# A change to a kernel

A Trainium2 kernel in raw Bass. Each change is traced through the code before it is run; then its result is given, and at the end why.

## The inputs

From the reference program:

~~~python
kernel_name = 'mk_adj_resnorm_d2_adj_r2_271b53'
~~~

The reference program's inputs, by name, type and shape:

~~~text
x: float32 [8, 1024, 128]
adj: float32 [1024, 1024]
L0_gnn_others_weight: float32 [128, 128]
L0_gnn_self_weight: float32 [128, 128]
L0_gnn_att_weight: float32 [256, 1]
L1_gnn_w3_w: float32 [128, 256]
L1_gnn_w3_b: float32 [128]
L1_gnn_u3_w: float32 [128, 128]
L1_gnn_u3_b: float32 [128]
L1_gnn_w4_w: float32 [128, 256]
L1_gnn_w4_b: float32 [128]
L1_gnn_w5_w: float32 [128, 256]
L1_gnn_w5_b: float32 [128]
L1_gnn_u5_w: float32 [128, 128]
L1_gnn_u5_b: float32 [128]
~~~

## The kernel

This version passes the check below. Parts that the changes do not touch are left out, as marked.

~~~python
from contextlib import ExitStack
from concourse import mybir
F32 = mybir.dt.float32
F32R = mybir.dt.float32r
ALU = mybir.AluOpType
ACT = mybir.ActivationFunctionType
AX_X = mybir.AxisListType.X
P = 128
NEG_BIG = -9000000000000000.0
ALPHA = 0.1
EPS = 1e-5
STEPS = 5
def two_layers(nc, x, adj, others_w, self_w, att_w, w3, w3_b, u3, u3_b, w4, w4_b, w5, w5_b, u5, u5_b, out):
    B, N, D = x.shape
    assert D == P and N % (2 * P) == 0 and B % 2 == 0
    NT = N // P
    HT = NT // 2
    H = N // 2
    assert H * 4 == 2048
    PAIRS = B // 2
    with ExitStack() as top:
        def psum(name):
            return top.enter_context(nc.psum_tensor(name, [P, H], F32))
        def sem(name):
            return top.enter_context(nc.semaphore(name))
        def sb(name, shape, dt=F32, ctx=top):
            return ctx.enter_context(nc.sbuf_tensor(name, shape, dt))
# ... lines 28 to 37 left out
        with ExitStack() as l0:
            def sb0(name, shape, dt=F32):
                return sb(name, shape, dt, l0)
            adj_in = x1[:, 0:NT // 2 * 2, :, :].rearrange("p b t d -> p (b t d)")\
                .rearrange("p (t n) -> p t n", n=N)
            neg = sb0("neg", [P, NT, H])
            mask = sb0("mask", [P, NT, H], F32R)
            part = sb0("part", [P, NT, NT])
            deg = sb0("deg", [P, NT])
            hi_neg = sb0("hi_neg", [P, NT])
            empty = sb0("empty", [P, NT])
            w_in = sb0("w_in", [P, 3, 2 * D])
            u_in = sb0("u_in", [P, 2, D])
            gates = sb0("gates", [P, 5, D])
            wo = sb0("wo", [P, D])
            ws = sb0("ws", [P, D])
            woT = sb0("woT", [P, D])
            att = sb0("att", [P, 2])
            att_rep = sb0("att_rep", [P, 3, D])
            wa_row = sb0("wa_row", [P, 2 * D])
            wa_rep = sb0("wa_rep", [P, D])
            x_in = sb0("x_in", [P, 2, HT, 2, D])
            c_product = sb0("c_product", [P, HT, 2 * D])
            xT = sb0("xT", [P, 2, N])
            s_row = sb0("s_row", [P, N])
            v_row = sb0("v_row", [P, 2, 2, H])
            c_raw = sb0("c_raw", [P, HT])
            c_lr = sb0("c_lr", [P, 2, HT])
            c_col = sb0("c_col", [P, NT])
            logit = sb0("logit", [P, 4, H])
            prob = sb0("prob", [P, NT, H])
            mx = sb0("mx", [P, NT])
            nmx = sb0("nmx", [P, NT])
            wexp = sb0("wexp", [P, NT])
            table_in = sb0("table_in", [P, 1])
            dw = sb0("dw", [P, NT])
            ssum = sb0("ssum", [P, NT])
            rs = sb0("rs", [P, NT])
            hs = sb0("hs", [P, NT, D])
            g = sb0("g", [P, NT, D])
            g_hi = sb0("g_hi", [P, NT, D], F32R)
            g_lo = sb0("g_lo", [P, NT, D], F32R)
            yT = sb0("yT", [P, N])
            y = sb0("y", [P, 2, NT, D])
            ystat = sb0("ystat", [P, NT, 6])
            ymv = sb0("ymv", [P, 2, NT, 2])
            yc = sb0("yc", [P, NT, D])
            yve = sb0("yve", [P, 2, NT])
            yrs = sb0("yrs", [P, NT])
            bT, bH, bV, bO = bank[0:2], bank[2:4], bank[4:6], bank[6:8]
            turn_bank = (bO[0], bO[1], bH[0], bH[1])
            adj_loaded = [sem(f"adj_loaded_{i}") for i in range(NT)]
            first_loaded = sem("first_loaded")
            ws_loaded = sem("ws_loaded")
            gates_loaded = sem("gates_loaded")
            gates_summed = sem("gates_summed")
# ... lines 94 to 107 left out
            s_copied = sem("s_copied")
            c_step = sem("c_step")
            c_ready = sem("c_ready")
            v_ready = sem("v_ready")
            h_in_psum = sem("h_in_psum")
            logit_ready = sem("logit_ready")
            nmx_ready = sem("nmx_ready")
            dw_ready = sem("dw_ready")
            prob_ready = sem("prob_ready")
            prob_used = sem("prob_used")
            wexp_ready = sem("wexp_ready")
# ... lines 119 to 133 left out
            with nc.Block() as block:
                @block.sync
                def _(sp):
# ... lines 137 to 150 left out
                    with sp.Fori(0, PAIRS - 1) as k:
                        for s in range(2):
                            sp.wait_ge(c_step, 4 * k + 2 * s + 1)
                            sp.dma_start(x_in[:, s], x[2 * k + 2 + s].rearrange("(q p a) f -> p q a f", p=P, a=2))\
                              .then_inc(x_loaded[s], 16)
                @block.gpsimd
                def _(pool):
# ... lines 158 to 163 left out
                    def gate_sums():
# ... lines 165 to 167 left out
                        pool.tensor_copy(gates[:, U5, :], u_in[:, 1, :])
                        pool.tensor_tensor(gates[:, W34, :], left[:, 0, :], right[:, 0, :], ALU.add)
                        pool.tensor_tensor(gates[:, W4, :], left[:, 1, :], right[:, 1, :], ALU.add)
                        pool.tensor_tensor(gates[:, W5, :], left[:, 2, :], right[:, 2, :], ALU.add).then_inc(gates_summed, 1)
                        pool.wait_ge(gates_summed, 1)
                        pool.tensor_tensor(gates[:, W34, :], gates[:, W34, :], gates[:, W4, :], ALU.subtract)\
                           .then_inc(gates_summed, 1)
                        pool.tensor_tensor(bias[:, 0:2], bias_in[:, 0:2], bias_in[:, 3:4].broadcast_to([P, 2]), ALU.add)
                        pool.tensor_tensor(bias[:, 2:3], bias_in[:, 2:3], bias_in[:, 4:5], ALU.add)
                    def split_g(b):
                        for half in range(2):
                            t = slice(half * HT, half * HT + HT)
                            pool.wait_ge(hs_ready, 2 * b + half + 1)
                            pool.wait_ge(wexp_ready, 2 * b + half + 1)
                            pool.tensor_tensor(g[:, t, :], hs[:, t, :],
                                               wexp[:, t].unsqueeze(2).broadcast_to([P, HT, D]), ALU.mult)\
                                .then_inc(g_ready, 1)
                        for half in range(2):
                            t = slice(half * HT, half * HT + HT)
                            pool.wait_ge(ghi_ready, 2 * b + half + 1)
                            pool.tensor_tensor(g_lo[:, t, :], g[:, t, :], g_hi[:, t, :].bitcast(F32), ALU.subtract)\
                                .then_inc(glo_ready, 1)
                    def norm(b, s):
                        pool.wait_ge(ymv_ready, b + 1)
                        pool.tensor_tensor(yc[:], y[:, s, :, :], ymv[:, s, :, 0:1].broadcast_to([P, NT, D]),
                                           ALU.subtract).then_inc(yc_ready, 1)
                        pool.wait_ge(yve_ready, b + 1)
                        pool.tensor_tensor(yrs[:], yve[:, s, :], minus_half[:], ALU.pow).then_inc(yrs_ready, 1)
                        pool.wait_ge(yrs_ready, b + 1)
                        pool.tensor_tensor(x1[:, b, :, :], yc[:], yrs[:].unsqueeze(2).broadcast_to([P, NT, D]),
                                           ALU.mult).then_inc(x1_ready, 1)
                        pool.wait_ge(x1_ready, b + 1)
                    gate_sums()
# ... lines 201 to 206 left out
                    norm(B - 2, 0)
                @block.scalar
                def _(act):
                    act.sem_inc(y_copied, 2)
                    def copy_x(b, s, first=False):
                        for half in range(2):
                            act.wait_ge(xT_in_psum, 2 * b + half + 1)
                            if not first:
                                act.wait_ge(yT_ready, 2 * b + half - 3)
                            act.activation(xT[:, s, half * H:half * H + H].rearrange("f (q p a) -> f q a p", p=P, a=2),
                                           bT[half][:].rearrange("f (q a p) -> f q a p", p=P, a=2), ACT.Identity)\
                               .then_inc(xT_copied, 1)
                    def copy_adjacency(ns):
                        for n in ns:
                            it, half = n // 2, n % 2
                            act.wait_ge(adj_turned, n + 1)
                            act.activation(adjT[:, half * HT:half * HT + HT, it * P:(it + 1) * P],
                                           turn_bank[n % 4][:].rearrange("p (t i) -> p t i", i=P), ACT.Identity)\
                               .then_inc(adjT_copied, 1)
                    def copy_rows(b):
                        for half in range(2):
                            act.wait_ge(s_in_psum, 2 * b + half + 1)
                            act.activation(s_row[:, half * H:half * H + H], bV[half][:], ACT.Identity)\
                               .then_inc(s_copied, 1)
                    def exponentials(b, first=False):
                        for half in range(2):
                            if not first:
                                act.wait_ge(nmx_ready, NT + 2 * (b - 1) + half + 1)
                                act.wait_ge(prob_used, 2 * b + half - 1)
                            for q in range(HT):
                                jt = half * HT + q
                                if first:
                                    act.wait_ge(nmx_ready, jt + 1)
                                act.activation(prob[:, jt, :], logit[:, q, :], ACT.Exp, bias=nmx[:, jt:jt + 1],
                                               accum_out=ssum[:, jt:jt + 1]).then_inc(prob_ready, 1)
                            act.wait_ge(dw_ready, 2 * b + half + 1)
                            act.activation(wexp[:, half * HT:half * HT + HT], dw[:, half * HT:half * HT + HT],
                                           ACT.Exp).then_inc(wexp_ready, 1)
                    def round_g(b):
                        for half in range(2):
                            t = slice(half * HT, half * HT + HT)
                            act.wait_ge(g_ready, 2 * b + half + 1)
                            act.activation(g_hi[:, t, :], g[:, t, :], ACT.Identity).then_inc(ghi_ready, 1)
                    def copy_y(b, dst):
                        for half in range(2):
                            act.wait_ge(y_in_psum, 2 * b + half + 1)
                            act.activation(dst[:, half * HT:half * HT + HT, :].rearrange("p t d -> p (t d)"),
                                           bO[half][:], ACT.Identity).then_inc(y_copied, 1)
                    copy_x(0, 0, first=True)
                    copy_adjacency(range(0, 2))
                    copy_rows(0)
                    copy_adjacency(range(2, 2 * NT))
                    copy_x(1, 1, first=True)
                    act.wait_ge(v_ready, 2)
                    copy_rows(1)
                    exponentials(0, first=True)
                    round_g(0)
                    with act.Fori(0, PAIRS - 1) as k:
                        for s in range(2):
                            b = 2 * k + s
# ... lines 267 to 278 left out
                def _(dve):
                    dve.wait_ge(first_loaded, 48)
                    dve.wait_ge(const_ready, 4)
                    dve.tensor_tensor(rs[:, 0:1], att[:, 0:1], att[:, 1:2], ALU.add).then_inc(setup_dve, 1)
                    for i in range(2):
                        dve.tensor_scalar(att_rep[:, i, :], att_rep[:, i, :], att[:, i:i + 1], None, ALU.mult)
                    dve.wait_ge(setup_dve, 1)
                    dve.tensor_scalar(att_rep[:, 2, :], att_rep[:, 2, :], rs[:, 0:1], None, ALU.mult)\
                       .then_inc(setup_dve, 1)
                    dve.wait_ge(setup_pe, 1)
                    dve.tensor_copy(woT[:], bank[4][:, 0:D]).then_inc(setup_dve, 1)
                    dve.wait_ge(setup_pe, 2)
                    dve.tensor_copy(wa_rep[:], bank[7][:, 2 * D:3 * D])
                    dve.tensor_copy(wa_row[:], bank[7][:, 0:2 * D]).then_inc(setup_dve, 1)
                    def gate_parts():
                        dve.wait_ge(gates_pe, 1)
                        dve.tensor_copy(gate_hi[:, 0:4, :].rearrange("p a d -> p (a d)"), bank[5][:]).then_inc(gates_split, 1)
                        dve.tensor_copy(gate_hi[:, 4, :], bank[4][:, 0:D]).then_inc(gates_split, 1)
                        dve.wait_ge(gates_split, 2)
                        dve.tensor_tensor(gate_lo[:, 0:4, :].rearrange("p a d -> p (a d)"), bank[5][:],
                                          gate_hi[:, 0:4, :].rearrange("p a d -> p (a d)").bitcast(F32), ALU.subtract)
                        dve.tensor_tensor(gate_lo[:, 4, :], bank[4][:, 0:D], gate_hi[:, 4, :].bitcast(F32),
                                          ALU.subtract).then_inc(gates_split, 1)
                    def v_rows(b, s):
                        dve.wait_ge(s_copied, 2 * b + 2)
                        for t in range(2):
                            dve.scalar_tensor_tensor(out=v_row[:, s, t, :], in0=s_row[:, t:N:2], scalar=ALPHA,
                                                     in1=s_row[:, t:N:2], op0=ALU.mult, op1=ALU.max)\
                               .then_inc(v_ready, 1)
                    def c_logits(b, s):
                        dve.wait_ge(xT_in_psum, 2 * b + 2)
                        dve.nop(nofuse=True)
                        for q in range(HT):
                            i = dve.tensor_tensor_reduce(c_product[:, q, :], x_in[:, s, q].rearrange("p a f -> p (a f)"),
                                                         wa_row[:], 1.0, 0.0, ALU.mult, ALU.add, c_raw[:, q:q + 1])
                        i.then_inc(c_step, 1)
                        dve.wait_ge(c_step, 2 * b + 1)
                        dve.scalar_tensor_tensor(out=c_lr[:, s, :], in0=c_raw[:], scalar=ALPHA, in1=c_raw[:],
                                                 op0=ALU.mult, op1=ALU.max).then_inc(c_step, 1)
                        dve.wait_ge(c_step, 2 * b + 2)
                    def rows(b, s):
                        c_logits(b, s)
                        v_rows(b, s)
                    def first_logits(half):
                        t = slice(half * HT, half * HT + HT)
                        dve.tensor_tensor(c_col[:, t], c_lr[:, 0, :], hi_neg[:, t], ALU.add).then_inc(c_ready, 1)
                        dve.wait_ge(c_ready, half + 1)
                        def minus_max(jt):
                            dve.wait_ge(logit_ready, jt + 1)
                            dve.tensor_scalar(nmx[:, jt:jt + 1], mx[:, jt:jt + 1], -1.0, None, ALU.mult)\
                               .then_inc(nmx_ready, 1)
                        for q in range(HT):
                            jt = half * HT + q
                            if half:
                                dve.wait_ge(prob_ready, q + 1)
                            dve.tensor_tensor_reduce(logit[:, q, :], v_row[:, 0, half, :], neg[:, jt, :],
                                                     1.0, c_col[:, jt:jt + 1], ALU.add, ALU.max,
                                                     mx[:, jt:jt + 1]).then_inc(logit_ready, 1)
                            if q:
                                minus_max(jt - 1)
                        minus_max(jt)
                        dve.tensor_tensor(dw[:, t], c_col[:, t], mx[:, t], ALU.subtract).then_inc(dw_ready, 1)
                    def logits(b, s, half):
                        t = slice(half * HT, half * HT + HT)
                        dve.wait_ge(c_step, 2 * b + 2)
                        dve.tensor_tensor(c_col[:, t], c_lr[:, s, :], hi_neg[:, t], ALU.add).then_inc(c_ready, 1)
                        dve.wait_ge(c_ready, 2 * b + half + 1)
                        for q in range(HT):
                            jt = half * HT + q
                            dve.wait_ge(prob_ready, NT * b + HT * half + q - HT + 1)
                            dve.nop(nofuse=True)
                            dve.tensor_tensor_reduce(logit[:, q, :], v_row[:, s, half, :], neg[:, jt, :],
                                                     1.0, c_col[:, jt:jt + 1], ALU.add, ALU.max,
                                                     mx[:, jt:jt + 1]).then_inc(logit_ready, 1)
                        dve.wait_ge(logit_ready, NT * b + HT * half + HT)
                        dve.tensor_scalar(nmx[:, t], mx[:, t], -1.0, None, ALU.mult).then_inc(nmx_ready, 1)
                        dve.tensor_tensor(dw[:, t], c_col[:, t], mx[:, t], ALU.subtract)\
                           .then_inc(dw_ready, 1)
                    def scale(b):
                        for half in range(2):
                            t = slice(half * HT, half * HT + HT)
                            dve.wait_ge(wexp_ready, 2 * b + half + 1)
                            dve.tensor_tensor(rs[:, t], wexp[:, t], deg[:, t], ALU.mult).then_inc(s_step, 1)
                            dve.wait_ge(s_step, 6 * b + 3 * half + 1)
                            dve.tensor_tensor(rs[:, t], rs[:, t], ssum[:, t], ALU.add).then_inc(s_step, 1)
                            dve.wait_ge(s_step, 6 * b + 3 * half + 2)
                            dve.reciprocal(rs[:, t], rs[:, t]).then_inc(s_step, 1)
                            dve.wait_ge(s_step, 6 * b + 3 * half + 3)
                            dve.wait_ge(h_in_psum, 2 * b + half + 1)
                            dve.tensor_tensor(hs[:, t, :], bH[half][:].rearrange("p (t d) -> p t d", d=D),
                                              rs[:, t].unsqueeze(2).broadcast_to([P, HT, D]), ALU.mult)\
                               .then_inc(hs_ready, 1)
                    def residual(b, s, half):
                        c = slice(half * H, half * H + H)
                        if half == 0:
                            dve.wait_ge(prob_used, 2 * b + 2)
                        else:
                            dve.wait_ge(o_in_psum, b + 1)
                        dve.tensor_tensor(yT[:, c], bO[half][:], xT[:, s, c], ALU.add).then_inc(yT_ready, 1)
                    def moments(b, s):
                        for half in range(2):
                            dve.wait_ge(y_copied, 2 * b + half + 3)
                            for q in range(HT):
                                t = half * HT + q
                                i = dve.bn_stats(ystat[:, t, :], y[:, s, t, :])
                            i.then_inc(ystat_ready, 1)
                        dve.wait_ge(ystat_ready, 2 * b + 2)
                        dve.nop(nofuse=True)
                        for t in range(NT):
                            i = dve.bn_aggr(ymv[:, s, t, :], ystat[:, t, :])
                        i.then_inc(ymv_ready, 1)
                        dve.wait_ge(ymv_ready, b + 1)
                        dve.tensor_scalar(yve[:, s, :], ymv[:, s, :, 1], EPS, None, ALU.add).then_inc(yve_ready, 1)
                    c_logits(0, 0)
                    for n in range(2 * NT):
                        it, half = n // 2, n % 2
                        t = slice(half * HT, half * HT + HT)
                        block_ = adjT[:, t, it * P:(it + 1) * P].bitcast(F32)
                        if n == NT:
                            v_rows(0, 0)
                        dve.wait_ge(adjT_copied, n + 1)
                        if it < HT:
                            dve.tensor_scalar(neg[:, t, it * P:(it + 1) * P], block_, 0.0, NEG_BIG, ALU.is_le, ALU.mult)
                        i = dve.tensor_reduce(part[:, it, t], block_, AX_X, ALU.max if it < HT else ALU.add)
                    i.then_inc(dve_reduced, 1)
                    dve.wait_ge(dve_reduced, 1)
                    dve.tensor_reduce(deg[:], part[:, HT:NT, :].rearrange("p i j -> p j i"), AX_X, ALU.add)\
                       .then_inc(degree_step, 1)
                    dve.tensor_reduce(empty[:], part[:, 0:HT, :].rearrange("p i j -> p j i"), AX_X, ALU.max)\
                       .then_inc(degree_step, 1)
                    dve.wait_ge(degree_step, 1)
                    dve.tensor_scalar(hi_neg[:], deg[:], 0.0, NEG_BIG, ALU.is_le, ALU.mult).then_inc(degree_step, 1)
                    dve.wait_ge(degree_step, 3)
                    first_logits(0)
                    dve.tensor_tensor(empty[:], empty[:], deg[:], ALU.max).then_inc(degree_step, 1)
                    dve.wait_ge(degree_step, 4)
                    dve.tensor_scalar(empty[:], empty[:], 0.0, None, ALU.is_le).then_inc(degree_step, 1)
                    dve.wait_ge(degree_step, 5)
                    dve.scalar_tensor_tensor(out=deg[:], in0=empty[:], scalar=float(H), in1=deg[:],
                                             op0=ALU.mult, op1=ALU.max)
                    first_logits(1)
                    scale(0)
                    rows(1, 1)
                    gate_parts()
                    for jt in range(NT):
                        dve.tensor_scalar(mask[:, jt, :], adjT[:, jt, H:N].bitcast(F32), 0.0, empty[:, jt:jt + 1],
                                          ALU.is_gt, ALU.max).then_inc(mask_ready, 1)
                    with dve.Fori(0, PAIRS - 1) as k:
                        for s in range(2):
                            b = 2 * k + s
                            logits(b + 1, 1 - s, 0)
                            logits(b + 1, 1 - s, 1)
                            residual(b, s, 0)
                            residual(b, s, 1)
                            scale(b + 1)
                            moments(b, s)
                            rows(b + 2, s)
                    logits(B - 1, 1, 0)
                    logits(B - 1, 1, 1)
                    residual(B - 2, 0, 0)
                    residual(B - 2, 0, 1)
                    scale(B - 1)
                    moments(B - 2, 0)
                    residual(B - 1, 1, 0)
                    residual(B - 1, 1, 1)
                @block.tensor
                def _(pe):
                    pe.wait_ge(const_ready, 4)
# ... lines 447 to 449 left out
                    for i in range(2):
                        pe.matmul(bank[7][:, i * D:(i + 1) * D], att_rep[:, i, :], woT[:], start=True, stop=True)
                    pe.matmul(bank[7][:, 2 * D:3 * D], woT[:], att_rep[:, 2, :], start=True, stop=True)\
                      .then_inc(setup_pe, 1)
                    pe.wait_ge(setup_dve, 4)
                    def turn_x(b, s, first=False):
                        pe.wait_ge(x_loaded[s], 8 * (b - s) + 16)
                        if not first:
                            pe.wait_ge(xT_copied, 2 * b)
                        for half in range(2):
                            for q in range(HT):
                                i = pe.transpose(bT[half][:, q * P:(q + 1) * P],
                                                 x_in[:, s, half * (HT // 2) + q // 2, q % 2, :], ident[:])
                            i.then_inc(xT_in_psum, 1)
                    def rows(b, s, first=False):
                        for half in range(2):
                            pe.wait_ge(xT_copied, 2 * b + half + 1)
                            if half == 0 and not first:
                                pe.wait_ge(s_copied, 2 * b)
                            pe.matmul(bV[half][:], wa_rep[:], xT[:, s, half * H:half * H + H], start=True, stop=True)\
                              .then_inc(s_in_psum, 1)
                    def turn_adjacency(ns):
                        for n in ns:
                            it, half = n // 2, n % 2
                            if half == 0:
                                pe.wait_ge(adj_loaded[it], 16)
                            if n >= 4:
                                pe.wait_ge(adjT_copied, n - 3)
                            for q in range(HT):
                                at = (half * HT + q) * P
                                i = pe.transpose(turn_bank[n % 4][:, q * P:(q + 1) * P], adj_in[:, it, at:at + P],
                                                 ident[:])
                            i.then_inc(adj_turned, 1)
                    def project(b, s, first=False):
                        for half in range(2):
                            if not first:
                                pe.wait_ge(hs_ready, 2 * b + half - 1)
                            for q in range(HT):
                                at = (half * HT + q) * P
                                i = pe.matmul(bH[half][:, q * D:(q + 1) * D], xT[:, s, at:at + P], wo[:],
                                              start=True, stop=True)
                            i.then_inc(h_in_psum, 1)
                    def attend(b, s):
                        pe.wait_ge(y_copied, 2 * b + 2)
                        for half in range(2):
                            pe.matmul(bO[half][:], ws[:], xT[:, s, half * H:half * H + H], start=True, stop=False)
                        for jt in range(NT):
                            if jt % HT == 0:
                                pe.wait_ge(hs_ready, 2 * b + jt // HT + 1)
                            i = pe.matmul(bO[0][:], hs[:, jt, :], prob[:, jt, :], start=False, stop=(jt == NT - 1))
                            if jt % HT == HT - 1:
                                i.then_inc(prob_used, 1)
                        for jt in range(NT):
                            if jt % HT == 0:
                                pe.wait_ge(glo_ready, 2 * b + jt // HT + 1)
                                pe.wait_ge(mask_ready, jt + HT)
                            pe.matmul(bO[1][:], g_hi[:, jt, :], mask[:, jt, :], start=False, stop=False)
                            i = pe.matmul(bO[1][:], g_lo[:, jt, :], mask[:, jt, :], start=False, stop=(jt == NT - 1))
                        i.then_inc(o_in_psum, 1)
                    def turn_back(b):
                        for half in range(2):
                            pe.wait_ge(yT_ready, 2 * b + half + 1)
                            for q in range(HT):
                                at = (half * HT + q) * P
                                i = pe.transpose(bO[half][:, q * P:(q + 1) * P], yT[:, at:at + P], ident[:])
                            i.then_inc(y_in_psum, 1)
                    turn_x(0, 0, first=True)
                    turn_adjacency(range(0, 2))
                    rows(0, 0, first=True)
                    turn_adjacency(range(2, 2 * NT))
                    turn_x(1, 1)
                    pe.wait_ge(adjT_copied, 2 * NT)
                    project(0, 0, first=True)
                    rows(1, 1)
                    pe.wait_ge(gates_summed, 2)
# ... lines 525 to 543 left out
        UNITS = range(4)
        with ExitStack() as l1:
            def sb1(name, shape, dt=F32):
                return sb(name, shape, dt, l1)
# ... lines 548 to 571 left out
            def per_unit(name):
                return [sem(f"{name}_{'AB'[u // 2]}{u % 2}") for u in UNITS]
# ... lines 574 to 614 left out
            def count(u, pair):
                return 4 * pair + (2, 3, 0, 1)[u] + 1
            def last_bank(u):
                return (bM if u // 2 == Bs else bC)[u % 2]
            def half_cols(u):
                return slice((u % 2) * H, (u % 2) * H + H)
            def half_tiles(u):
                return slice((u % 2) * HT, (u % 2) * HT + HT)
            def flat(ap):
                return ap.rearrange("p t d -> p (t d)")
            def rounds(eng, body, close):
                with eng.Fori(0, PAIRS - 1) as pair:
                    with eng.Fori(1, STEPS) as step:
                        body(pair * STEPS + step, pair * (STEPS - 1) + step)
                    close(pair, pair * STEPS + STEPS, True)
                with eng.Fori(1, STEPS) as step:
                    body(step + (PAIRS - 1) * STEPS, step + (PAIRS - 1) * (STEPS - 1))
                close(PAIRS - 1, PAIRS * STEPS, False)
            with nc.Block() as block:
                @block.sync
                def _(sp):
                    def store(pair, units):
                        for u in units:
                            sp.wait_ge(normal, count(u, pair))
                            sp.dma_start(out[2 * pair + u // 2].rearrange("(t p) f -> p t f", p=P)[:, half_tiles(u), :],
                                         y[u][:]).then_inc(stored, 16)
# ... lines 641 to 651 left out
                def _(pool):
                    def split_hT(u, n):
                        c, s = half_cols(u), u // 2
                        pool.wait_ge(h_done[u], n)
                        pool.nop(nofuse=True)
                        pool.tensor_scalar(hT_hi[s][:, c], hT[s][:, c], 1.0, 1.0, ALU.mult, ALU.mult).then_inc(hT_hi_done[u], 1)
                        pool.wait_ge(hT_hi_done[u], n)
                        pool.tensor_tensor(hT_lo[s][:, c], hT[s][:, c], hT_hi[s][:, c].bitcast(F32), ALU.subtract)\
                            .then_inc(hT_lo_done[u], 1)
                    def centre(u, pair):
                        pool.wait_ge(ymv_done, count(u, pair))
                        pool.tensor_tensor(y[u][:], y[u][:], ymv[:, u, :, 0:1].broadcast_to([P, HT, D]), ALU.subtract)\
                            .then_inc(centred, 1)
                    def normalise(u, pair):
                        pool.wait_ge(ve_done, count(u, pair))
                        pool.tensor_tensor(yrs[:, u, :], yve[:, u, :], minus_half[:, 0:HT], ALU.pow).then_inc(rs_done, 1)
                        pool.wait_ge(rs_done, count(u, pair))
                        pool.tensor_tensor(y[u][:], y[u][:], yrs[:, u, :].unsqueeze(2).broadcast_to([P, HT, D]),
                                           ALU.mult).then_inc(normal, 1)
                    def deviation(u, pair):
                        pool.wait_ge(ve_done, count(u, pair))
                        pool.tensor_tensor(yrs[:, u, :], yve[:, u, :], minus_half[:, 0:HT], ALU.pow).then_inc(rs_done, 1)
                        pool.wait_ge(rs_done, count(u, pair))
                        pool.tensor_tensor(shift[:, u, :], minus_mean[:, u, :], yrs[:, u, :], ALU.mult)\
                            .then_inc(shift_done, 1)
                    def finish_layer0():
                        last = x1[:, B - 1, :, :]
                        pool.wait_ge(mv0_done, 1)
                        pool.tensor_tensor(last, last, mv0[:, :, 0:1].broadcast_to([P, NT, D]), ALU.subtract)\
                            .then_inc(centred0, 1)
                        pool.wait_ge(ve0_done, 1)
                        pool.tensor_tensor(rs0[:], ve0[:], minus_half[:], ALU.pow).then_inc(rs0_done, 1)
                        pool.wait_ge(centred0, 1)
                        pool.wait_ge(rs0_done, 1)
                        pool.tensor_tensor(last, last, rs0[:].unsqueeze(2).broadcast_to([P, NT, D]), ALU.mult)\
                            .then_inc(x1_complete, 1)
                    def start(u, b, n):
                        t = half_tiles(u)
                        pool.wait_ge(hN_hi_done[u], n)
                        pool.tensor_tensor(hN_lo[u // 2][:, t, :], x1[:, b, t, :], hN_hi[u // 2][:, t, :].bitcast(F32),
                                           ALU.subtract).then_inc(hN_lo_done[u], 1)
                    def body(n, turns):
                        for u in (2, 3, 0, 1):
                            split_hT(u, n + 1)
# ... lines 696 to 721 left out
                    def round_m(u, n):
                        act.wait_ge(m_done[u], n)
                        act.activation(m_hi[u][:], bM[u % 2][:], ACT.Identity).then_inc(m_hi_done[u], 1)
                    def reset_gate(u, n):
                        act.wait_ge(r_in_psum[u], n)
                        act.activation(r[u][:], bG[u % 2][:], ACT.Sigmoid, bias=bias[:, 1:2]).then_inc(r_done[u], 1)
                    def update_gate(u, n):
                        act.wait_ge(z_in_psum[u], n)
                        act.activation(z[u][:], bG[u % 2][:], ACT.Sigmoid, bias=bias[:, 0:1]).then_inc(z_done[u], 1)
                    def round_rh(u, n):
                        act.wait_ge(rh_done[u], n)
                        act.activation(rh_hi[u][:], r[u][:], ACT.Identity).then_inc(rh_hi_done[u], 1)
                    def candidate(u, n):
                        act.wait_ge(cand_in_psum[u], n)
                        act.activation(cand[u][:], bC[u % 2][:], ACT.Tanh, bias=bias[:, 2:3]).then_inc(cand_done[u], 1)
                    def round_h(u, turns):
                        act.wait_ge(turned[u], turns)
                        act.activation(flat(hN_hi[u // 2][:, half_tiles(u), :]), bX[u % 2][:], ACT.Identity)\
                           .then_inc(hN_hi_done[u], 1)
                    def start(u, b):
                        t = half_tiles(u)
                        act.activation(hN_hi[u // 2][:, t, :], x1[:, b, t, :], ACT.Identity).then_inc(hN_hi_done[u], 1)
                    def first_h(u, pair):
                        act.wait_ge(first_turned, count(u, pair))
                        act.activation(hT[u // 2][:, half_cols(u)], bX[u % 2][:], ACT.Identity).then_inc(h_done[u], 1)
# ... lines 747 to 807 left out
                    def normalise(u, pair, k):
                        act.wait_ge(shift_done, k + 1)
                        for q in range(HT):
                            i = act.activation(y[u][:, q, :], y[u][:, q, :], ACT.Identity, bias=shift[:, u, q:q + 1],
                                               scale=yrs[:, u, q:q + 1])
                        i.then_inc(normal, 1)
# ... lines 814 to 825 left out
                def _(dve):
                    def rest_of_m(u, n):
                        dve.wait_ge(m_hi_done[u], n)
                        dve.tensor_tensor(m_lo[u][:], bM[u % 2][:], m_hi[u][:].bitcast(F32), ALU.subtract)\
                           .then_inc(m_lo_done[u], 1)
                    def reset_h(u, n):
                        dve.wait_ge(r_done[u], n)
                        dve.tensor_tensor(r[u][:], r[u][:], hT[u // 2][:, half_cols(u)], ALU.mult).then_inc(rh_done[u], 1)
                    def round_rh(u, n):
                        dve.wait_ge(rh_done[u], n)
                        dve.tensor_copy(rh_hi[u][:], r[u][:]).then_inc(rh_hi_done[u], 1)
                    def rest_of_rh(u, n):
                        dve.wait_ge(rh_hi_done[u], n)
                        dve.tensor_tensor(rh_lo[u][:], r[u][:], rh_hi[u][:].bitcast(F32), ALU.subtract)\
                           .then_inc(rh_lo_done[u], 1)
                    def difference(u, n):
                        dve.wait_ge(cand_done[u], n)
                        dve.tensor_tensor(cand[u][:], cand[u][:], hT[u // 2][:, half_cols(u)], ALU.subtract)\
                           .then_inc(diff_done[u], 1)
                    def gated(u, n):
                        dve.wait_ge(diff_done[u], n)
                        dve.tensor_tensor(cand[u][:], cand[u][:], z[u][:], ALU.mult).then_inc(zdiff_done[u], 1)
                    def new_h(u, n, final=False):
                        h = hT[u // 2][:, half_cols(u)]
                        dve.wait_ge(zdiff_done[u], n)
                        if final:
                            dve.tensor_tensor(cand[u][:], cand[u][:], h, ALU.add).then_inc(last_h, 1)
                        else:
                            dve.tensor_tensor(h, cand[u][:], h, ALU.add).then_inc(h_done[u], 1)
                    def middle(n, final=False, next_b=None):
                        reset_h(2, n)
                        round_rh(2, n)
# ... lines 858 to 873 left out
                        for u in (0, 1):
                            rest_of_rh(u, n)
                    def last_part(n, final=False):
                        for u in (0, 1):
                            difference(u, n)
                        for u in (0, 1):
                            gated(u, n)
                        for u in (0, 1):
                            new_h(u, n, final)
                    def rest_of_h(u, n):
                        dve.wait_ge(hN_hi_done[u], n + 1)
                        t = half_tiles(u)
                        dve.tensor_tensor(flat(hN_lo[u // 2][:, t, :]), bX[u % 2][:],
                                          flat(hN_hi[u // 2][:, t, :]).bitcast(F32), ALU.subtract)\
                           .then_inc(hN_lo_done[u], 1)
                    def bring(u, b):
                        dve.tensor_copy(r[u][:], flat(x1[:, b, half_tiles(u), :])).then_inc(first_here, 1)
                    def residual(u, b, pair):
                        dve.wait_ge(last_turned, count(u, pair))
                        dve.wait_ge(y_free, pair + 1)
                        dve.tensor_tensor(y[u][:], last_bank(u)[:].rearrange("p (t d) -> p t d", d=D),
                                          x1[:, b, half_tiles(u), :], ALU.add).then_inc(y_done, 1)
                    def moments(us, pair):
                        for u in us:
# ... lines 898 to 907 left out
                        for u in us:
                            dve.wait_ge(ymv_done, count(u, pair))
                            dve.tensor_scalar(minus_mean[:, u, :], ymv[:, u, :, 0], -1.0, None, ALU.mult)
                            dve.tensor_scalar(yve[:, u, :], ymv[:, u, :, 1], EPS, None, ALU.add).then_inc(ve_done, 1)
                    def body(n, turns):
                        for u in (0, 1):
                            rest_of_m(u, n)
                        middle(n)
                        rest_of_h(2, n)
                        rest_of_h(3, n)
                        last_part(n)
                        rest_of_m(2, n + 1)
                        rest_of_h(0, n)
                        rest_of_h(1, n)
                        rest_of_m(3, n + 1)
# ... lines 923 to 959 left out
                    for u in (2, 3):
                        t = half_tiles(u)
                        dve.wait_ge(hN_hi_done[u], 1)
                        dve.tensor_tensor(hN_lo[1][:, t, :], x1[:, 1, t, :], hN_hi[1][:, t, :].bitcast(F32),
                                          ALU.subtract).then_inc(hN_lo_done[u], 1)
                    for u in (0, 1):
                        bring(u, 0)
# ... lines 967 to 973 left out
                    dve.wait_ge(mv0_done, 1)
                    dve.tensor_scalar(ve0[:], mv0[:, :, 1], EPS, None, ALU.add).then_inc(ve0_done, 1)
                    rest_of_m(2, 1)
                    rest_of_m(3, 1)
                    rounds(dve, body, close)
                @block.tensor
                def _(pe):
                    def adjacency(u, n, k0, k1):
                        s, dst = u // 2, bM[u % 2][:]
                        for k in range(k0, k1):
                            part, jt = (hN_hi, k) if k < NT else (hN_lo, k - NT)
                            if jt % HT == 0 and u % 2 == 0:
                                done = hN_hi_done if k < NT else hN_lo_done
                                pe.wait_ge(done[2 * s + jt // HT], n)
                            i = pe.matmul(dst, part[s][:, jt, :], adjT[:, jt, half_cols(u)],
                                          start=(k == 0), stop=(k == 2 * NT - 1))
                        if k1 == 2 * NT:
                            i.then_inc(m_done[u], 1)
                    def product(dst, gate, hi, lo, first=False, last=False, onto=False, lo_ready=None):
                        pe.matmul(dst, gate_hi[:, gate, :], hi, start=first, stop=False, skip_group_check=onto)
                        pe.matmul(dst, gate_lo[:, gate, :], hi, start=False, stop=False, skip_group_check=onto)
                        if lo_ready:
                            pe.wait_ge(*lo_ready)
                        return pe.matmul(dst, gate_hi[:, gate, :], lo, start=False, stop=last, skip_group_check=onto)
                    def reset_sum(u, n):
                        c, s = half_cols(u), u // 2
                        pe.wait_ge(hT_lo_done[u], n)
                        product(bG[u % 2][:], U3, hT_hi[s][:, c], hT_lo[s][:, c], first=True)
                        pe.wait_ge(m_lo_done[u], n)
                        product(bG[u % 2][:], W4, m_hi[u][:], m_lo[u][:], last=True).then_inc(r_in_psum[u], 1)
                    def update_sum(u, n):
                        pe.wait_ge(r_done[u], n)
                        product(bG[u % 2][:], W34, m_hi[u][:], m_lo[u][:], last=True, onto=True).then_inc(z_in_psum[u], 1)
                    def candidate_m(u):
                        product(bC[u % 2][:], W5, m_hi[u][:], m_lo[u][:], first=True)
                    def candidate_h(u, n):
                        pe.wait_ge(rh_hi_done[u], n)
                        product(bC[u % 2][:], U5, rh_hi[u][:], rh_lo[u][:], last=True,
                                lo_ready=(rh_lo_done[u], n)).then_inc(cand_in_psum[u], 1)
                    def turn(src, dst):
                        for q in range(HT):
                            i = pe.transpose(dst[:, q * P:(q + 1) * P], src[:, q * P:(q + 1) * P], ident[:])
                        return i
                    def turn_h(u, n):
                        pe.wait_ge(h_done[u], n + 1)
                        turn(hT[u // 2][:, half_cols(u)], bX[u % 2]).then_inc(turned[u], 1)
                    def turn_last(u, pair):
                        pe.wait_ge(last_h, count(u, pair))
                        turn(cand[u][:], last_bank(u)).then_inc(last_turned, 1)
                    def turn_first(u, pair):
                        pe.wait_ge(first_here, count(u, pair))
                        turn(r[u][:], bX[u % 2]).then_inc(first_turned, 1)
# ... lines 1026 to 1093 left out
_INS = ['x', 'adj', 'L0_gnn_others_weight', 'L0_gnn_self_weight', 'L0_gnn_att_weight', 'L1_gnn_w3_w', 'L1_gnn_w3_b',
        'L1_gnn_u3_w', 'L1_gnn_u3_b', 'L1_gnn_w4_w', 'L1_gnn_w4_b', 'L1_gnn_w5_w', 'L1_gnn_w5_b', 'L1_gnn_u5_w',
        'L1_gnn_u5_b']
def kernel(**inputs):
# ... lines 1098 to 1103 left out
    for name in _INS:
        a = _np.ascontiguousarray(inputs[name])
        arrays[f"in_{name}_dram"] = a
        args.append(nc.dram_tensor(f"in_{name}_dram", a.shape, _mybir.dt.from_np(a.dtype), kind="ExternalInput").ap())
    out = nc.dram_tensor("out_0_dram", inputs["x"].shape, _mybir.dt.float32, kind="ExternalOutput").ap()
# ... lines 1109 to 1112 left out
~~~

## The check

Each version is built for the chip and then run in the instruction-level simulator with its race detector on. The run must end, and the outputs must be finite and agree with the reference within bounds. A version can fail by a data race, a semaphore race, a deadlock, NaN or inf, wrong values, a read of memory that it has not written, or a refusal by the build. The simulator fills memory that was never written with NaN and refuses most reads of bytes that still belong to an earlier tile.

## Change 1, to the kernel above

~~~diff
--- before.py
+++ after.py
@@ -62,8 +62,8 @@
             s_row = sb0("s_row", [P, N])
             v_row = sb0("v_row", [P, 2, 2, H])
             c_raw = sb0("c_raw", [P, HT])
-            c_lr = sb0("c_lr", [P, 2, HT])
-            c_col = sb0("c_col", [P, NT])
+            c_lr = sb0("c_lr", [P, HT])
+            c_col = sb0("c_col", [P, 2, 2, HT])
             logit = sb0("logit", [P, 4, H])
             prob = sb0("prob", [P, NT, H])
             mx = sb0("mx", [P, NT])
@@ -231,12 +231,10 @@
                     def exponentials(b, first=False):
                         for half in range(2):
                             if not first:
-                                act.wait_ge(nmx_ready, NT + 2 * (b - 1) + half + 1)
                                 act.wait_ge(prob_used, 2 * b + half - 1)
                             for q in range(HT):
                                 jt = half * HT + q
-                                if first:
-                                    act.wait_ge(nmx_ready, jt + 1)
+                                act.wait_ge(nmx_ready, NT * b + jt + 1)
                                 act.activation(prob[:, jt, :], logit[:, q, :], ACT.Exp, bias=nmx[:, jt:jt + 1],
                                                accum_out=ssum[:, jt:jt + 1]).then_inc(prob_ready, 1)
                             act.wait_ge(dw_ready, 2 * b + half + 1)
@@ -313,47 +311,38 @@
                                                          wa_row[:], 1.0, 0.0, ALU.mult, ALU.add, c_raw[:, q:q + 1])
                         i.then_inc(c_step, 1)
                         dve.wait_ge(c_step, 2 * b + 1)
-                        dve.scalar_tensor_tensor(out=c_lr[:, s, :], in0=c_raw[:], scalar=ALPHA, in1=c_raw[:],
+                        dve.scalar_tensor_tensor(out=c_lr[:], in0=c_raw[:], scalar=ALPHA, in1=c_raw[:],
                                                  op0=ALU.mult, op1=ALU.max).then_inc(c_step, 1)
                         dve.wait_ge(c_step, 2 * b + 2)
                     def rows(b, s):
                         c_logits(b, s)
+                        c_column(b, s)
                         v_rows(b, s)
-                    def first_logits(half):
-                        t = slice(half * HT, half * HT + HT)
-                        dve.tensor_tensor(c_col[:, t], c_lr[:, 0, :], hi_neg[:, t], ALU.add).then_inc(c_ready, 1)
-                        dve.wait_ge(c_ready, half + 1)
-                        def minus_max(jt):
-                            dve.wait_ge(logit_ready, jt + 1)
+                    def c_column(b, s):
+                        dve.tensor_tensor(c_col[:, s], c_lr[:].unsqueeze(1).broadcast_to([P, 2, HT]),
+                                          hi_neg[:].rearrange("p (a q) -> p a q", q=HT), ALU.add).then_inc(c_ready, 1)
+                    def logits(b, s, half, first=False):
+                        def minus_max(q):
+                            jt = half * HT + q
+                            dve.wait_ge(logit_ready, NT * b + jt + 1)
                             dve.tensor_scalar(nmx[:, jt:jt + 1], mx[:, jt:jt + 1], -1.0, None, ALU.mult)\
                                .then_inc(nmx_ready, 1)
                         for q in range(HT):
                             jt = half * HT + q
-                            if half:
-                                dve.wait_ge(prob_ready, q + 1)
-                            dve.tensor_tensor_reduce(logit[:, q, :], v_row[:, 0, half, :], neg[:, jt, :],
-                                                     1.0, c_col[:, jt:jt + 1], ALU.add, ALU.max,
+                            if q == 0:
+                                dve.wait_ge(c_ready, b + 1)
+                                dve.wait_ge(v_ready, 2 * b + 2)
+                            if half or not first:
+                                dve.wait_ge(prob_ready, NT * b + jt - HT + 1)
+                            dve.nop(nofuse=True)
+                            dve.tensor_tensor_reduce(logit[:, q, :], v_row[:, s, half, :], neg[:, jt, :],
+                                                     1.0, c_col[:, s, half, q:q + 1], ALU.add, ALU.max,
                                                      mx[:, jt:jt + 1]).then_inc(logit_ready, 1)
                             if q:
-                                minus_max(jt - 1)
-                        minus_max(jt)
-                        dve.tensor_tensor(dw[:, t], c_col[:, t], mx[:, t], ALU.subtract).then_inc(dw_ready, 1)
-                    def logits(b, s, half):
+                                minus_max(q - 1)
+                        minus_max(HT - 1)
                         t = slice(half * HT, half * HT + HT)
-                        dve.wait_ge(c_step, 2 * b + 2)
-                        dve.tensor_tensor(c_col[:, t], c_lr[:, s, :], hi_neg[:, t], ALU.add).then_inc(c_ready, 1)
-                        dve.wait_ge(c_ready, 2 * b + half + 1)
-                        for q in range(HT):
-                            jt = half * HT + q
-                            dve.wait_ge(prob_ready, NT * b + HT * half + q - HT + 1)
-                            dve.nop(nofuse=True)
-                            dve.tensor_tensor_reduce(logit[:, q, :], v_row[:, s, half, :], neg[:, jt, :],
-                                                     1.0, c_col[:, jt:jt + 1], ALU.add, ALU.max,
-                                                     mx[:, jt:jt + 1]).then_inc(logit_ready, 1)
-                        dve.wait_ge(logit_ready, NT * b + HT * half + HT)
-                        dve.tensor_scalar(nmx[:, t], mx[:, t], -1.0, None, ALU.mult).then_inc(nmx_ready, 1)
-                        dve.tensor_tensor(dw[:, t], c_col[:, t], mx[:, t], ALU.subtract)\
-                           .then_inc(dw_ready, 1)
+                        dve.tensor_tensor(dw[:, t], c_col[:, s, half, :], mx[:, t], ALU.subtract).then_inc(dw_ready, 1)
                     def scale(b):
                         for half in range(2):
                             t = slice(half * HT, half * HT + HT)
@@ -409,14 +398,15 @@
                     dve.wait_ge(degree_step, 1)
                     dve.tensor_scalar(hi_neg[:], deg[:], 0.0, NEG_BIG, ALU.is_le, ALU.mult).then_inc(degree_step, 1)
                     dve.wait_ge(degree_step, 3)
-                    first_logits(0)
+                    c_column(0, 0)
+                    logits(0, 0, 0, first=True)
                     dve.tensor_tensor(empty[:], empty[:], deg[:], ALU.max).then_inc(degree_step, 1)
                     dve.wait_ge(degree_step, 4)
                     dve.tensor_scalar(empty[:], empty[:], 0.0, None, ALU.is_le).then_inc(degree_step, 1)
                     dve.wait_ge(degree_step, 5)
                     dve.scalar_tensor_tensor(out=deg[:], in0=empty[:], scalar=float(H), in1=deg[:],
                                              op0=ALU.mult, op1=ALU.max)
-                    first_logits(1)
+                    logits(0, 0, 1, first=True)
                     scale(0)
                     rows(1, 1)
                     gate_parts()
~~~

### Trace

1. Hunks in order.
- Allocation: `c_lr` shrinks from [P, 2, HT] to [P, HT]. `c_col` grows from [P, NT] to [P, 2, 2, HT].
- ScalarE `exponentials`: the per-half wait on `nmx_ready` goes, and every exponential waits for `NT * b + jt + 1`.
- VectorE `c_logits` writes `c_lr[:]`. `rows` calls a new `c_column(b, s)`, which fills `c_col[:, s]` and raises `c_ready` once per batch.
- `first_logits` and the old `logits` merge into one `logits(b, s, half, first)`, with waits on `c_ready`, `v_ready`, `prob_ready` and `logit_ready`, and a `minus_max` per column.
- Start-up: `c_column(0, 0)`, then `logits(0, 0, 0, first=True)` and `logits(0, 0, 1, first=True)`.

2. Sizes. `assert H * 4 == 2048` gives H = 512, N = 1024, NT = 8, HT = 4. `c_lr` goes from 32 to 16 bytes per partition and `c_col` from 32 to 64. The growth is too small for a space sum.

3. Are the new operands legal? In `c_column`, `c_col[:, s]` is [P, 2, 4]. `c_lr[:].unsqueeze(1).broadcast_to([P, 2, HT])` is [P, 2, 4] with a zero step in the middle, and `hi_neg` rearranged with q=4 is [P, 2, 4]. All are F32 in SBUF starting at partition 0, so the different-quadrant hazard in the Trainium skill's VectorE page does not arise. The broadcast is on a source, not on the output. In the reduction, `c_col[:, s, half, q:q + 1]` is [P, 1]. In `dw`, `c_col[:, s, half, :]` is [P, 4] against `mx[:, t]`, [P, 4]. Column (half, q) holds `c_lr[q] + hi_neg[half*4+q]`, the value the old `c_col[:, jt]` held.

4. Can one `c_lr` serve both parities? `c_logits(0, 0)` writes it, and `c_column(0, 0)` reads it after the adjacency loop. The next writer is `rows(1, 1)`, after both halves of `logits(0, ...)`, which waited for `c_ready` 1. In the loop `rows(b+2, s)` writes it, waits `c_step` 2(b+2)+2, and `c_column` reads it immediately. The next overwrite is one iteration later, after `logits` has waited for that column's `c_ready`. No batch reads another's `c_lr`.

5. Is the read after write inside VectorE covered? The VectorE page of the Trainium skill warns that the DRAIN does not make a same-engine read after write safe. For `c_lr` the wait is `dve.wait_ge(c_step, 2 * b + 2)` at the end of `c_logits`. For `hi_neg` it is `dve.wait_ge(degree_step, 3)`, met only by the degree, empty and hi_neg writes together. For `c_col` it is `dve.wait_ge(c_ready, b + 1)`.

6. `c_ready` counts: `c_column(0,0)` gives 1, `rows(1,1)` gives 2, and k=0, s=0 `rows(2,0)` gives 3. `logits(0)` waits for 1. Iteration b=0 runs `logits(1,1,·)` waiting for 2. Iteration b=1 runs `logits(2,0,·)` waiting for 3. The last loop pass, b=B-3, ends with `rows(B-1, 1)`, count B, and the trailing `logits(B-1, 1, ·)` waits for B. Each wait is met by exactly one producer, on one queue.

7. `v_ready` counts: two per batch. `v_rows(0,0)` at `n == NT` gives 2, and `rows(1,1)` gives 4. `logits(b)` waits for 2b+2, and both increments precede it. The ScalarE wait `act.wait_ge(v_ready, 2)` keeps its meaning.

8. Is `c_col[:, s]` overwritten while live? `rows(b+2, s)` replaces the column last read by `logits(b, s, 1)` and its `dw`, one iteration earlier on the same in-order queue. Between them, `logits(b+1, 1-s)` reads the other parity. Later VectorE waits on VectorE increments, such as `logit_ready`, lie in between, so the old readers have finished.

9. `nmx_ready` counts: one per jt, eight per batch. Batch 0 ends at 8, batch 1 at 16. `exponentials(1)` with jt=0 waits for 9, jt=7 for 16. For batch b, column jt the increment is number 8b+jt+1, exactly the wait. The old mixed count is gone on both sides. The ScalarE loop lines are partly left out; the visible helper is the one reader shown.

10. `logit_ready` counts: also eight per batch. `minus_max(q-1)` waits for 8b+half*4+q, which is TTR number jt-1. TTR q was issued before that wait, so the count may be one higher, which is harmless. `minus_max(3)` waits for 8b+half*4+4, and that also covers `mx[:, t]` for `dw`.

11. Slot reuse of `logit[:, q, :]`: the writer waits for `NT * b + jt - HT + 1`. Batch 0, half 1, q=0 waits for 1, its first exponential. Batch 1, jt=0 waits for 5, exponential jt=4 of batch 0. Batch 1, jt=7 waits for 12, jt=3 of batch 1. Each is exactly the previous user of the slot. Batch 0 half 0 skips the wait and meets fresh slots.

12. Can `nmx`, `ssum` or `dw` be hit now that exponentials start earlier? `nmx[jt]` of batch b is rewritten after `prob_ready` ≥ 8b+jt-3, while its old reader is number 8b+jt-7. `ssum` of batch b is read by `scale(b)`, which VectorE runs, with `s_step` waits, before `logits(b+1)`. The first exponential of b+1 needs `nmx_ready` 8(b+1)+1, issued after that. `dw[:, t]` of the older batch was consumed before the `wexp_ready` wait of `scale`. Within a half ScalarE reads an `nmx` column only after its own `nmx_ready` wait, while VectorE may go on to later columns.

13. Does `s_row` lose protection? `exponentials(b+1)` still cannot pass before `v_rows(b+1)`, since `logits` waits for its `v_ready` before the first `nmx` increment. Where the ScalarE loop places `copy_rows` is left out; the printed order is not weakened.

14. Can a cycle form? TTR jt=4 of batch b needs exponential 0, which needs `nmx` 0, issued right after TTR 1. Exponential 4 needs the half 0 `wexp`, which needs `dw_ready` 2b+1, issued at the end of half 0, before TTR 4. TTR 7 needs exponential 3, whose `nmx` came from `minus_max(HT - 1)` of half 0. `prob_used` waits are as before, and ScalarE waits for no later VectorE work than it did.

15. `deg` after the merge: the final `deg` write has no increment of its own, but `logits(0, 0, 1)` follows with waits for `logit_ready` 5 to 8, raised by later VectorE instructions, before `scale(0)` reads it. `empty` is read for the mask later still. The `nop` stands between the waits and each reduction, so the start-up reductions take the same form as the loop's.

16. Forecast. No fault was found. The riskiest new access is the read of `c_col[:, s, half, q:q + 1]` prepared an iteration ahead through the single `c_lr`; it is closed by `dve.wait_ge(c_ready, b + 1)` with `dve.wait_ge(c_step, 2 * b + 2)` before the column is made. The left-out ScalarE loop is the remaining uncertainty. The version is expected to pass.

Verdict before the run: it passes the check (chance of passing: 91 in 100).

### Result

The version passed the check.

## Why change 1 passed

A near version failed with a data race:

~~~text
RaceCondition: Single-core race (core 0)
READ(v_row) without proper synchronization with prior op WRITE(v_row) which is DVE instruction #171, but this READ is only synchronized with DVE instructions through #170.
Prior Instruction I-834 : DVE TensorScalarPtr wait:S[s_copied]>=R[DVE_tmp_819] out=[dt.float32@v_row_set:[[2048, 128], [1, 512]]] in=[dt.float32@s_row_set:[[1024, 128], [2, 512]], 0.1, dt.float32@s_row_set:[[1024, 128], [2, 512]]] op0=AluOpType.mult reverse0=False op1=AluOpType.max reverse1=False apply_transpose=False is_tensor_scalar_addr=False is_scalar_tensor_tensor=True is_tensor_tensor_scan=False negate_second_output=False  update:S[v_ready]++1
[cut]
~~~

From that version to this one:

~~~diff
--- before.py
+++ after.py
@@ -332,4 +332,5 @@
                             if q == 0:
                                 dve.wait_ge(c_ready, b + 1)
+                                dve.wait_ge(v_ready, 2 * b + 2)
                             if half or not first:
                                 dve.wait_ge(prob_ready, NT * b + jt - HT + 1)
~~~

The tightest place is the read of `v_row[:, s, half, :]` in `logits`. Change 1 moved the column sum out of `logits` into `rows`, where the order is `c_column(b, s)` and then `v_rows(b, s)`. So `dve.wait_ge(c_ready, b + 1)` proves only that the instruction before the two `v_row` writes has finished. `dve.wait_ge(v_ready, 2 * b + 2)` covers both writes: two increments per batch, 2b+2 after batch b.

The near version differs by exactly that wait. Its message says the READ is "only synchronized with DVE instructions through #170", while the `v_row` write is #171. That fits #170 being `c_column` and #171 the t=0 write. The register in its `s_copied` wait likely places it in the loop's `rows(b + 2, s)`, which nothing separates from the next iteration's `logits`.

In the kernel before the change, `logits` itself wrote `c_col` after `v_rows` and waited for `c_ready` at `2 * b + half + 1`, so that wait covered the rows too. At start-up, batch 0's rows precede `dve.wait_ge(dve_reduced, 1)`.

The deciding rule is the VectorE skill page's: the DRAIN does not make a same-engine read after write safe. The message applies the same rule. Chip behaviour of the near version is not run.

The trace in hindsight. The forecast was right. Step 7 decides the real risk: it counts two `v_ready` increments per batch and the wait for 2b+2. It does not say that `c_ready` no longer covers `v_row`, and step 16 ranks the `c_col` read as riskiest instead, so the critical line was checked but not recognised as the one that holds the change together. Steps 9 and 13 rest partly on the left-out ScalarE loop; the pass settles, for the simulator, their doubt about where the exponentials and `copy_rows` stand.

To carry over. When a same-engine producer is moved so that its semaphore is raised before another write that the old wait also covered, check which instructions each remaining wait proves finished, and give the uncovered VectorE write its own wait.
